# A change to a kernel

A Trainium2 kernel in raw Bass. Each change is traced through the code before it is run; then its result is given, and at the end why.

## The inputs

From the reference program:

~~~python
kernel_name = 'mk_macaron_d2_jaxref_r8_693ff9'
~~~

The reference program's inputs, by name, type and shape:

~~~text
L0_attn_hidden_states: float32 [4, 1024, 128]
L0_attn_in_proj_w: float32 [512, 128]
L0_attn_out_proj_w: float32 [128, 256]
L0_attn_conv_w_f: float32 [256, 4]
L0_attn_conv_b_f: float32 [256]
L0_attn_x_proj_w_f: float32 [40, 256]
L0_attn_dt_proj_w_f: float32 [256, 8]
L0_attn_dt_proj_b_f: float32 [256]
L0_attn_A_log_f: float32 [256, 16]
L0_attn_D_f: float32 [256]
L0_attn_conv_w_r: float32 [256, 4]
L0_attn_conv_b_r: float32 [256]
L0_attn_x_proj_w_r: float32 [40, 256]
L0_attn_dt_proj_w_r: float32 [256, 8]
L0_attn_dt_proj_b_r: float32 [256]
L0_attn_A_log_r: float32 [256, 16]
L0_attn_D_r: float32 [256]
L0_ffn_Wr1: float32 [128, 32]
L0_ffn_br1: float32 [32]
L0_ffn_Wr2: float32 [32, 8]
L0_ffn_br2: float32 [8]
L0_ffn_Ws1: float32 [128, 512]
L0_ffn_bs1: float32 [512]
L0_ffn_Ws2: float32 [512, 128]
L0_ffn_bs2: float32 [128]
L0_ffn_We1: float32 [8, 128, 512]
L0_ffn_be1: float32 [8, 512]
L0_ffn_We2: float32 [8, 512, 128]
L0_ffn_be2: float32 [8, 128]
L1_attn_w_in: float32 [384, 128]
L1_attn_b_in: float32 [384]
L1_attn_w_out: float32 [128, 128]
L1_attn_b_out: float32 [128]
L1_ffn_w1_w: float32 [512, 128]
L1_ffn_w1_s: float32 [512]
L1_ffn_w2_w: float32 [512, 128]
L1_ffn_w2_s: float32 [512]
L1_ffn_h1_w: float32 [512, 512]
L1_ffn_h1_s: float32 [512]
L1_ffn_h2_w: float32 [512, 512]
L1_ffn_h2_s: float32 [512]
L1_ffn_w3_w: float32 [128, 512]
L1_ffn_w3_s: float32 [128]
~~~

## The kernel

This version passes the check below. Parts that the changes do not touch are left out, as marked.

~~~python
from contextlib import ExitStack
import numpy as np
import concourse.bass as bass
from concourse import mybir
F32 = mybir.dt.float32
F32R = mybir.dt.float32r
ACT = mybir.ActivationFunctionType
ALU = mybir.AluOpType
AX = mybir.AxisListType.X
P = 128
NBATCH, SEQ = 4, 1024
TOKENS = NBATCH * SEQ
TILES = TOKENS // P
BLK = 512
# ... lines 15 to 20 left out
class Chain:
    def __init__(self, eng, sem, base=0):
        self.eng, self.sem, self.base, self.n = eng, sem, base, 0
    def step(self, ins):
        self.n += 1
        ins.then_inc(self.sem, 1)
        return ins
    def join(self):
        wait(self.eng, self.sem, self.base + self.n)
# ... lines 30 to 46 left out
def norm_stats(nc, dve, chain, x_tile, stats, mv, spare):
# ... lines 48 to 50 left out
    chain.step(last)
    chain.join()
# ... lines 53 to 56 left out
def moe_ffn(nc, tag, x, ident, w):
# ... lines 58 to 61 left out
    with ExitStack() as ctx:
# ... lines 63 to 108 left out
        s_cst = sem("cst")
        s_pre = sem("pre")
# ... lines 111 to 118 left out
        s_gch = sem("gch")
# ... lines 120 to 133 left out
        with nc.Block() as block:
            @block.sync
            def _(sp):
# ... lines 137 to 140 left out
                for n, (kind, j) in enumerate(pieces):
# ... lines 142 to 146 left out
            def _(pe):
                def up(b, par, j, first=False):
                    if first:
                        pe.wait_ge(s_wsp, 2 * j + 1)
                    for k in range(KC):
# ... lines 152 to 156 left out
                        c = slice(k * P, (k + 1) * P)
# ... lines 158 to 161 left out
                def down(b, par, j, first=False):
# ... lines 163 to 166 left out
                    for k in range(KC):
                        wait(pe, s_hl, NUP * b + KC * j + k + 1)
                        c = slice(k * P, (k + 1) * P)
# ... lines 170 to 232 left out
                pe.wait_ge(s_pre, 5)
# ... lines 234 to 245 left out
            def _(act):
# ... lines 247 to 289 left out
                act.wait_ge(s_pre, 5)
# ... lines 291 to 300 left out
            def _(dve):
# ... lines 302 to 396 left out
                def run_block(b, par, first=False):
                    ch = Chain(dve, s_gch, GATED + CHAIN * b)
# ... lines 399 to 437 left out
                ch = Chain(dve, s_gch)
                norm(0, ch)
                dve.wait_ge(s_small, 16 * 8)
                dve.tensor_copy(wr1h[:], wr1s[:]).then_inc(s_pre, 1)
                dve.tensor_copy(be2h[:], be2s[:]).then_inc(s_pre, 1)
                dve.tensor_copy(sel[:], sels[:]).then_inc(s_pre, 1)
                dve.wait_ge(s_pre, 2)
                dve.tensor_tensor(wr1l[:], wr1s[:], wr1h[:].bitcast(F32), ALU.subtract).then_inc(s_pre, 1)
                dve.tensor_tensor(be2l[:], be2s[:], be2h[:].bitcast(F32), ALU.subtract).then_inc(s_pre, 1)
# ... lines 447 to 461 left out
            def _(pool):
                def rstd_of(b):
                    wait(pool, s_mv, b + 1)
                    pool.tensor_tensor(veps[:], mv[:, :, 1], eps[:], ALU.add).then_inc(s_ve, 1)
                    wait(pool, s_ve, b + 1)
                    wait(pool, s_xn, b)
                    pool.tensor_tensor(rstd[:], veps[:], mhalf[:], ALU.pow).then_inc(s_rstd, 1)
# ... lines 469 to 474 left out
                def run_block(b, par):
                    exp_second(b)
                    rstd_of(b + 1)
# ... lines 478 to 487 left out
                pool.memset(mhalf[:], -0.5).then_inc(s_cst, 1)
                pool.memset(eps[:], EPS).then_inc(s_cst, 1)
                pool.wait_ge(s_cst, 2)
                rstd_of(0)
# ... lines 492 to 498 left out
def ternary_ffn(nc, tag, x, ident, w):
# ... lines 500 to 503 left out
    with ExitStack() as ctx:
# ... lines 505 to 525 left out
        s_cst = sem("cst")
        s_gch = sem("gch")
# ... lines 528 to 560 left out
        with nc.Block() as block:
# ... lines 562 to 569 left out
            def _(pe):
                def passes(out, piece, c, a, rhs_h, rhs_l, start, stop):
                    c = slice(c * P, (c + 1) * P)
# ... lines 573 to 701 left out
            def _(dve):
# ... lines 703 to 751 left out
                def pair(i, first=False):
                    ch = Chain(dve, s_gch, 2 + 2 * i)
# ... lines 754 to 763 left out
                ch = Chain(dve, s_gch)
# ... lines 765 to 777 left out
            def _(pool):
                def rstd_of(b):
                    wait(pool, s_mv, b + 1)
                    pool.tensor_tensor(veps[:], mv[:, :, 1], eps[:], ALU.add).then_inc(s_ve, 1)
                    wait(pool, s_ve, b + 1)
                    wait(pool, s_xn, b)
                    pool.tensor_tensor(rstd[:], veps[:], mhalf[:], ALU.pow).then_inc(s_rstd, 1)
                pool.memset(mhalf[:], -0.5).then_inc(s_cst, 1)
                pool.memset(eps[:], EPS).then_inc(s_cst, 1)
                pool.wait_ge(s_cst, 2)
                rstd_of(0)
                rstd_of(1)
                with pool.Fori(1, NPAIR + 1) as i:
                    rstd_of(2 * i)
                    rstd_of(2 * i + 1)
        ph.clear()
def mamba(nc, tag, x, ident, w):
# ... lines 795 to 798 left out
    NCH = SEQ // BLK
    TPS = SEQ // P
    PADW = 3
    PAIRS = NS * NCH
# ... lines 803 to 805 left out
    SILU = {0: 14, 1: 19}
# ... lines 807 to 810 left out
    def uses_of(stage, d):
# ... lines 812 to 819 left out
        if has_side(stage, d):
            uses.update({v: ("xproj", 0, c) for c, v in enumerate(XPROJ[d])})
            uses.update({v: ("dt", m % 2, m // 2) for m, v in enumerate(DTPROJ[d])})
        return uses
    def has_side(stage, d):
        return stage in ("first", "mid") or (stage, d) in (("pre", 1), ("last", 0))
    def has_scan(stage):
        return stage not in ("pre", "tail")
    HALVES = {"pre": [1], "first": [0, 1], "mid": [0, 1], "last": [0, 1], "tail": [0]}
    LIST = {st: [(d, v, u) for d in ds for v, u in sorted(uses_of(st, d).items())] for st, ds in HALVES.items()}
    COUNTED = {"O": lambda k: True, "D": lambda k: k in ("T", "out"), "A": lambda k: k not in ("T", "out")}
    def through(what, stage, i, d, v):
        n = lambda st: sum(COUNTED[what](u[0]) for _, _, u in LIST[st])
        base = 0
        if stage != "pre":
            base += n("pre")
        if stage in ("mid", "last", "tail"):
# ... lines 837 to 840 left out
    def all_halves(half, eng):
        half("pre", -1, 1)
# ... lines 843 to 852 left out
    with ExitStack() as ctx:
# ... lines 854 to 864 left out
        mhalf, one = sb("mhalf", [P, TILES]), sb("one", [P, 1])
        stats, mv = sb("stats", [P, TILES, 6]), sb("mv", [P, TILES, 2])
        veps, rstd = sb("veps", [P, TILES]), sb("rstd", [P, TILES])
        xn = sb("xn", [P, TPS, P])
# ... lines 869 to 888 left out
        s_cst, s_aexp, s_pre = sem("cst"), sem("aexp"), sem("pre")
        s_mv, s_ve, s_rstd = sem("mv"), sem("ve"), sem("rstd")
        s_gch = sem("gch")
# ... lines 892 to 908 left out
        def chunk(c):
            return slice(c * BLK, (c + 1) * BLK)
        with nc.Block() as block:
# ... lines 912 to 918 left out
            def _(pe):
                def rows(i, d, q):
                    n, c, _ = units[d][2 * q]
                    Q = (2 * i + d) * PAIRS + q
                    if q == 0:
                        wait(pe, s_bcs, 2 * i + d + 1)
                    wait(pe, s_bx, 2 * (Q - 1))
                    pe.matmul(Bp[:, q % 2, :], sel[:, n, :], bcs[:, d, chunk(c)], start=True, stop=True)\
                      .then_inc(s_B, 1)
                    wait(pe, s_cb, Q)
                    pe.matmul(Cp[:], sel[:, NS + n, :], bcs[:, d, chunk(c)], start=True, stop=True)\
                      .then_inc(s_C, 1)
                def o_use(stage, i, d, v, use):
# ... lines 932 to 939 left out
                    elif kind in ("x", "z"):
                        f = slice(part * P + (256 if kind == "z" else 0), (part + 1) * P + (256 if kind == "z" else 0))
# ... lines 942 to 967 left out
                def half(stage, i, d):
                    uses = uses_of(stage, d)
                    if (stage, d) == ("first", 0):
                        pe.wait_ge(s_pre, 4)
# ... lines 972 to 974 left out
                    for v in range(PAIRS):
                        if stage == "pre" and v == 4:
                            pe.wait_ge(s_pre, 2)
# ... lines 978 to 988 left out
            def _(act):
# ... lines 990 to 993 left out
                act.wait_ge(s_cst, 3)
# ... lines 995 to 1040 left out
                def copy_c(i, d, v):
                    Q = (2 * i + d) * PAIRS + v
                    wait(act, s_C, Q + 1)
                    wait(act, s_hc, 2 * (Q - RING) + 2)
# ... lines 1045 to 1051 left out
                def half(stage, i, d):
                    uses = uses_of(stage, d)
                    for v in range(PAIRS):
# ... lines 1055 to 1065 left out
                        if v == SILU[d] and has_side(stage, d):
# ... lines 1067 to 1069 left out
            def _(dve):
                def statistics(tiles, ch):
                    for t in tiles:
                        last = dve.bn_stats(stats[:, t, :], x[:, t * P:(t + 1) * P])
                    ch.step(last)
                    ch.join()
                    for t in tiles:
                        last = dve.bn_aggr(mv[:, t, :], stats[:, t, :])
                    last.then_inc(s_mv, 1)
                statistics(range(TPS), Chain(dve, s_gch))
                dve.wait_ge(s_cst, 3)
                dve.wait_ge(s_aexp, 2)
                dve.tensor_scalar(aneg[:], aneg[:], -1.0, None, ALU.mult).then_inc(s_pre, 1)
                dve.tensor_tensor(wil[:], wi[:], wih[:].bitcast(F32), ALU.subtract).then_inc(s_pre, 1)
                dve.wait_ge(s_sel, 32)
                for k in range(2):
                    dve.tensor_copy(sel[:, NS * k:NS * (k + 1), :], sels[k]).then_inc(s_pre, 1)
                dve.wait_ge(s_rstd, 1)
                CH_SIDE, CH_SKIP = HALF * TAPS - 1 + 1 + 4, 4
                def normalize(ii):
                    for t in range(TPS):
                        last = dve.tensor_scalar(xn[:, t, :], x[:, bass.ds((ii * TPS + t) * P, P)],
                                                 mv[:, bass.ds(ii * TPS + t, 1), 0:1].rearrange("p a b -> p (a b)"),
                                                 rstd[:, bass.ds(ii * TPS + t, 1)], ALU.subtract, ALU.mult)
                    last.then_inc(s_xn, 1)
                def conv(i, d, n, ch):
                    ii, e, k = side(i, d)
                    s, h = n // HALF, n % HALF
                    if n == 0:
                        wait(dve, s_Oa, through("A", *x_last(i, d)))
                    off = PADW - s if e == 0 else PADW + s
                    src = xpad[:, h, off:off + SEQ]
                    tap = convw[:, e, h, TAPS - 1 - s:TAPS - s]
                    if s == 0:
                        ins = dve.tensor_scalar(xs[:, e, h, :], src, tap, None, ALU.mult)
                    else:
                        ch.join()
                        ins = dve.scalar_tensor_tensor(xs[:, e, h, :], src, tap, xs[:, e, h, :], ALU.mult, ALU.add)
                    if n < HALF * TAPS - 1:
                        ch.step(ins)
                    else:
                        ins.then_inc(s_cv, 1)
                def x_last(i, d):
                    if isinstance(i, int):
                        if i <= 0:
                            return ("pre", -1, 1, 8) if (i, d) in ((-1, 1), (0, 0)) else ("first", 0, 1, 8)
                        return "mid", i - 1, 1, 8
                    return ("mid", i, 1, 8) if d == 1 else ("mid", i, -1, 0)
                def split_rows(stage, i, d, ch):
                    ii, e, k = side(i, d)
                    wait(dve, s_Oa, through("A", stage, i, d, XPROJ[d][1]))
                    ch.step(dve.tensor_copy(bcs[:, e, :], dbl[0:DBC, :]))
                    ch.join()
                    dve.tensor_tensor(bcs[32:64, e, :], dbl[32:64, :], bcs[32:64, e, :].bitcast(F32), ALU.subtract)\
                       .then_inc(s_bcs, 1)
                def softplus(i, d, use, ch):
                    kind, part, c = use
                    ii, e, k = side(i, d)
                    m = 2 * c + part
                    wait(dve, s_ln, 4 * k + m + 1)
                    ch.step(dve.scalar_tensor_tensor(co[:], uu[:], 1.0, ee[:], ALU.subtract, ALU.subtract))
                    ch.join()
                    wait(dve, s_sr, 4 * k + m + 1)
                    dve.tensor_tensor(dt[:, e, part, chunk(c)], rl[:, m % 2, :], co[:], ALU.subtract).then_inc(s_dt, 1)
                def skip(d, n, ch):
                    h, c = n % 2, n // 2
                    if d == 0:
                        ch.step(dve.tensor_scalar(ys[:, h, c, :], xs[:, 0, h, chunk(c)], vecs[:, 2, 0, h:h + 1],
                                                  None, ALU.mult))
                    else:
                        ch.step(dve.scalar_tensor_tensor(ys[:, h, c, :], xs[:, 1, h, chunk(c)],
                                                         vecs[:, 2, 1, h:h + 1], ys[:, h, c, :],
                                                         ALU.mult, ALU.add))
                def gate(i):
                    wait(dve, s_y, (2 * i + 2) * UNITS)
                    wait(dve, s_gch, 2 + CH_SIDE + (CH_SIDE + CH_SKIP) * (2 * i + 2)
                         - (CH_SIDE if i is NBATCH - 1 else 0))
                    for k in range(4):
                        c, h = k // 2, k % 2
                        dve.tensor_tensor(ys[:, h, c, :], ys[:, h, c, :], Y[:, 2 * c + h, :], ALU.add)\
                           .then_inc(s_ye, 1)
                    wait(dve, s_zs, i + 1)
                    for k in range(4):
                        c, h = k // 2, k % 2
                        wait(dve, s_ye, 4 * i + k + 1)
                        dve.tensor_tensor(ys[:, h, c, :], ys[:, h, c, :], zs[:, h, chunk(c)], ALU.mult)\
                           .then_inc(s_g, 1)
                def half(stage, i, d):
                    uses = uses_of(stage, d)
                    J = 2 * i + d
                    ch = Chain(dve, s_gch, 1 if stage == "pre" else 2 + CH_SIDE + (CH_SIDE + CH_SKIP) * J)
                    for v in range(PAIRS + 1):
                        if v == 0 and d == 1 and has_side(stage, d):
# ... lines 1163 to 1169 stand in the diff
                                n, c, h = units[d][g]
                                wait(dve, s_B, J * PAIRS + v + 1)
                                if g == 0:
                                    wait(dve, s_u, 4 * (J + 1))
                                dve.tensor_tensor(bx[:, g % RING, :], u[:, d, h, chunk(c)], Bp[:, v % 2, :],
                                                  ALU.mult).then_inc(s_bx, 1)
                                if g:
                                    scan(J, d, g - 1)
                            if v == PAIRS - 1:
                                scan(J, d, UNITS - 1)
                        if v == GATE and d == 0 and stage != "first":
                            gate(i - 1)
                        if has_side(stage, d):
                            if CONV[d] <= v < CONV[d] + HALF * TAPS:
                                conv(i, d, v - CONV[d], ch)
                            if v == XPROJ[d][1] + 2:
                                split_rows(stage, i, d, ch)
                            if v - 4 in uses and uses[v - 4][0] == "dt":
                                softplus(i, d, uses[v - 4], ch)
                        if has_scan(stage) and v == SKIP[d]:
                            if d == 1:
                                ch.join()
                            for n in range(4):
                                skip(d, n, ch)
                        if v - 2 in uses and uses[v - 2][0] == "T":
                            c = uses[v - 2][2]
                            wait(dve, s_xh, 2 * (i + 1) + c + 1)
                            dve.tensor_tensor(xl[:, chunk(c)], O[:], xh[:, chunk(c)].bitcast(F32), ALU.subtract)\
                               .then_inc(s_Od, 1)
                        if v - 2 in uses and uses[v - 2][0] == "out":
                            c = uses[v - 2][2]
                            wait(dve, s_O, through("O", stage, i, d, v - 2))
                            xb = x[:, bass.ds((i - 1) * SEQ + c * BLK, BLK)]
                            dve.tensor_tensor(xb, xb, O[:], ALU.add).then_inc(s_Od, 1)
                def scan(J, d, g):
                    n, c, h = units[d][g]
                    G = J * UNITS + g
                    wait(dve, s_dA, G + 1)
                    wait(dve, s_bx, G + 1)
                    wait(dve, s_hc, G - RING + 1)
                    s = g % RING
                    if c == (0 if d == 0 else NCH - 1):
                        init = 0.0
                    else:
                        wait(dve, s_scan, G - 1)
                        prev = (g - 2) % RING
                        init = H[:, prev, BLK - 1:BLK] if d == 0 else H[:, prev, 0:1]
                    if d == 0:
                        dve.tensor_tensor_scan(H[:, s, :], dA[:, g % ARING, :], bx[:, s, :], init, ALU.mult, ALU.add)\
                           .then_inc(s_scan, 1)
                    else:
                        dve.tensor_tensor_scan(H[:, s, ::-1], dA[:, g % ARING, ::-1], bx[:, s, ::-1], init,
                                               ALU.mult, ALU.add).then_inc(s_scan, 1)
                all_halves(half, dve)
            @block.gpsimd
            def _(pool):
                pool.memset(mhalf[:], -0.5).then_inc(s_cst, 1)
                pool.memset(one[:], 1.0).then_inc(s_cst, 1)
                pool.memset(xpad[:], 0.0).then_inc(s_cst, 1)
                pool.wait_ge(s_cst, 3)
                for n, t in enumerate((slice(0, TPS), slice(TPS, TILES))):
                    pool.wait_ge(s_mv, n + 1)
                    pool.tensor_scalar(veps[:, t], mv[:, t, 1], EPS, None, ALU.add).then_inc(s_ve, 1)
                    pool.wait_ge(s_ve, n + 1)
                    pool.tensor_tensor(rstd[:, t], veps[:, t], mhalf[:, t], ALU.pow).then_inc(s_rstd, 1)
                def half(stage, i, d):
                    uses = uses_of(stage, d)
                    ii, e, k = side(i, d)
                    J = 2 * i + d
                    for v in range(PAIRS + 1):
                        if v - 3 in uses and uses[v - 3][0] == "dt":
                            kind, part, c = uses[v - 3]
                            m = 2 * c + part
                            wait(pool, s_ln, 4 * k + m + 1)
                            pool.tensor_tensor(rl[:, m % 2, :], rl[:, m % 2, :], ln[:], ALU.add).then_inc(s_sr, 1)
                        if has_scan(stage) and v < PAIRS:
                            for g in (2 * v, 2 * v + 1):
                                G = J * UNITS + g
                                wait(pool, s_scan, G + 1)
                                wait(pool, s_cb, J * PAIRS + v + 1)
# ... lines 1250 to 1259 left out
def attention(nc, tag, x, ident, w):
    GROUPS, GH = 4, 4
    HD = 8
    ROWS = P // GH
    NCH, TPS = SEQ // BLK, SEQ // P
# ... lines 1265 to 1272 left out
    DIAG = [v for v, (c, kt) in enumerate(STEPS) if kt >= TPB * c]
    def slot_uses(stage, g):
# ... lines 1275 to 1278 left out
        if stage == "pre":
            uses.update({-7: ("xT", 0, 0, 0), -6: ("xT", 0, 0, 1), -5: ("Q", 0, 0, 0), -4: ("Q", 0, 0, 1),
                         -3: ("K", 0, 0, 0), -2: ("K", 0, 0, 1), -1: ("V", 0, 0, 0)})
# ... lines 1282 to 1287 left out
        if stage != "last" or g + 2 < GROUPS:
            rel, n = (g + 2) // GROUPS, (g + 2) % GROUPS
            uses.update({0: ("Q", rel, n, 0), 2: ("Q", rel, n, 1), 4: ("K", rel, n, 0), 5: ("K", rel, n, 1),
                         6: ("V", rel, n // 2, n % 2)})
        if stage != "last" or g + 1 < GROUPS:
            uses[7] = ("max", (g + 1) // GROUPS, (g + 1) % GROUPS, 0)
        if stage in ("mid", "last"):
# ... lines 1295 to 1298 left out
        if stage in ("first", "mid") and g == 1:
            uses[10], uses[11] = ("xT", 1, 0, 0), ("xT", 1, 0, 1)
        return uses
    SLOTS = {"pre": [-1], "first": [0, 1, 2, 3], "mid": [0, 1, 2, 3], "last": [0, 1, 2, 3], "tail": [0]}
    LIST = {st: [(g, v, u) for g in gs for v, u in sorted(slot_uses(st, g).items())]
            for st, gs in SLOTS.items()}
    def copies(stage, g, v):
        uses = slot_uses(stage, g)
        use = uses.get(v - 2) if v < 0 else uses.get({9: 0, 10: 2}.get(v))
        return use if use and use[0] == "Q" else None
    WEIGHT = {"M": lambda k: 1, "D": lambda k: k not in ("Q", "K", "oT"), "A": lambda k: k in ("Q", "K", "oT"),
              "C": lambda k: {"norm": 1, "O": 2}.get(k, 0)}
    def total(w, stage, keep=lambda g, v: True):
        return sum(int(WEIGHT[w](u[0])) for g, v, u in LIST[stage] if keep(g, v))
    def base(w, stage, i):
        if stage == "pre":
            return 0
        n = total(w, "pre")
# ... lines 1317 to 1320 left out
    def through(w, stage, i, g, v):
        if g >= SLOTS[stage][0]:
            return base(w, stage, i) + total(w, stage, lambda gg, vv: (gg, vv) <= (g, v))
        prev = {"first": "pre", "mid": "mid", "last": "mid", "tail": "last"}[stage]
        last = SLOTS[prev][-1]
        return base(w, stage, i) - total(w, prev, lambda gg, vv: gg == last and vv > v)
    def steps(stage):
        return range(-7, NT) if stage == "pre" else range(9) if stage == "tail" else range(NT)
    def use_before(stage, g, v, back):
        v -= back
        if v < 0 and stage != "pre":
# ... lines 1332 to 1336 left out
    def has_exp(stage):
        return stage not in ("pre", "tail")
    def has_max(stage, g):
        return stage != "tail" and not (stage == "last" and g + 1 == GROUPS)
    def all_slots(slot, eng):
        slot("pre", 0, -1)
# ... lines 1343 to 1350 left out
    with ExitStack() as ctx:
# ... lines 1352 to 1365 left out
        mhalf, zero = sb("mhalf", [P, TILES]), sb("zero", [P, TPB, GH])
        spare = sb("spare", [P, 4])
        stats, mv = sb("stats", [P, TILES, 6]), sb("mv", [P, TILES, 2])
        veps, rstd = sb("veps", [P, TILES]), sb("rstd", [P, TILES])
        xn = sb("xn", [P, TPS, P])
        xh, xl = sb("xh", [P, SEQ], F32R), sb("xl", [P, SEQ], F32R)
        qf, qh = sb("qf", [P, 2, BLK]), sb("qh", [P, 2, BLK], F32R)
        Q, K = sb("Q", [P, GROUPS * GH, SEQ], F32R), sb("K", [P, GROUPS, SEQ], F32R)
        V = sb("V", [P, TPS, GROUPS * GH, ROWS])
        mx, mx0, mxh = sb("mx", [P, 2, TPS, GH]), sb("mx0", [P, TPS - TPB, GH]), sb("mxh", [P, 2, TPB, GH], F32R)
        mt = sb("mt", [P, NCH, TPB, P])
# ... lines 1377 to 1379 left out
        on = sb("on", [P, TPS, P])
# ... lines 1381 to 1385 left out
        s_ld, s_cst, s_wh, s_pre = sem("ld"), sem("cst"), sem("wh"), sem("pre")
        s_mv, s_ve, s_rstd = sem("mv"), sem("ve"), sem("rstd")
        s_gch, s_pch = sem("gch"), sem("pch")
# ... lines 1389 to 1398 left out
        def chunk(c):
            return slice(c * BLK, (c + 1) * BLK)
        def tile(t):
            return slice(t * P, (t + 1) * P)
        def head(j):
            return slice(ROWS * j, ROWS * (j + 1))
        with nc.Block() as block:
# ... lines 1406 to 1410 left out
            def _(pe):
# ... lines 1412 to 1415 left out
                def max_unit(G, g, s):
# ... lines 1417 to 1422 left out
                    mm = pe.matmul(out, Q[:, g * GH + j, tile(t)], K[:, g, c * BLK:c * BLK + cols],
# ... lines 1424 to 1427 left out
                def exp_unit(stage, i, g, v, j):
# ... lines 1429 to 1435 left out
                    pe.matmul(W[:, 3 + u % 3, 0:BLK - r * P], K[:, g, tile(kt)],
                              Q[:, g * GH + j, c * BLK + r * P:(c + 1) * BLK],
                              start=True, stop=True).then_inc(s_T, 1)
                def value_step(G, g, v):
# ... lines 1440 to 1443 left out
                    for j in range(GH):
# ... lines 1445 to 1450 left out
                        pe.matmul(PV[head(j), r * P:], V[:, kt, g * GH + j, :], pt[:, u % PR, 0:BLK - r * P],
                                  start=kt == 0, stop=kt == TPB * (c + 1) - 1).then_inc(s_pv, 1)
                def m_use(stage, i, g, v, use):
# ... lines 1454 to 1457 left out
                    if kind in ("max", "norm", "xT", "oT"):
                        if kind == "max":
                            wait(pe, s_sp, 2 * G + c + 1)
                            src = [mt[:, c, t, :] for t in range(TPB)]
                        elif kind == "norm":
                            wait(pe, s_ov, 2 * G + c + 1)
                            src = [ov[:, c, tile(t)] for t in range(TPB)]
                        elif kind == "xT":
                            wait(pe, s_xn, i + rel + 1)
                            src = [xn[:, TPB * c + t, :] for t in range(TPB)]
                        else:
                            src = [on[:, TPB * c + t, :] for t in range(TPB)]
                        for t in range(TPB):
                            mm = pe.transpose(M[:, tile(t)], src[t], ident[:])
                    elif kind in ("Q", "K"):
                        k = n if kind == "Q" else GROUPS + n
                        mm = passes(M[:], wh[:, k, :], wl[:, k, :], xh[:, chunk(c)], xl[:, chunk(c)])
                    elif kind == "V":
                        f = slice(n * GV, (n + 1) * GV)
                        for t in range(TPB):
                            tt = tile(TPB * c + t)
                            mm = passes(M[:, t * GV:(t + 1) * GV], xh[:, tt], xl[:, tt],
                                        wvh[:, f], wvl[:, f])
                    else:
                        for t in range(TPB):
                            mm = pe.matmul(M[:, tile(t)], oT[:, c, tile(t)], wo[:], start=True, stop=True)
                    mm.then_inc(s_M, 1)
                def slot(stage, i, g):
                    G = i * GROUPS + g
                    uses = slot_uses(stage, g)
                    for v in steps(stage):
                        if v == -5:
                            pe.wait_ge(s_pre, 3)
                        for j in range(GH):
                            if has_exp(stage):
                                exp_unit(stage, i, g, v, j)
                            if has_max(stage, g) and v >= 0:
                                if v == 0 and j == 0:
                                    wait(pe, s_q, 2 * G + 4)
                                    wait(pe, s_st, 4 * G + 8)
                                max_unit(G + 1, (g + 1) % GROUPS, SPS * v + j)
                            if j == 1 and v > 0 and has_exp(stage):
                                value_step(G, g, v - 1)
                            if j == 1 and v == 0 and stage != "pre" and (stage, g) != ("first", 0):
                                value_step(G - 1, (g - 1) % GROUPS, NT - 1)
                        if v in uses:
                            m_use(stage, i, g, v, uses[v])
                all_slots(slot, pe)
            @block.scalar
            def _(act):
                act.wait_ge(s_ld, 16 * len(LOADS))
                act.activation(wh[:], wst[:], ACT.Copy).then_inc(s_wh, 1)
                act.activation(wvh[:], wvs[:], ACT.Copy).then_inc(s_wh, 1)
                def exp_unit(i, g, v, j):
                    c, kt = STEPS[v]
                    r = max(0, kt - TPB * c)
                    u = v * GH + j
                    n = (i * GROUPS + g) * NT * GH + u
                    wait(act, s_T, n + 1)
                    wait(act, s_pv, n - PR + 1)
                    act.activation(pt[:, u % PR, 0:BLK - r * P], W[:, 3 + u % 3, 0:BLK - r * P],
                                   ACT.Exp).then_inc(s_exp, 1)
                def take_out(stage, i, g, c):
                    G = i * GROUPS + g - c
                    wait(act, s_pv, (G * NT + (TPB if c == 0 else NT)) * GH)
                    if not (isinstance(G, int) and G == 0):
                        wait(act, s_M, through("M", stage, i, g - 1, 9 if c == 0 else 3))
                    act.activation(ov[:, c, :], PV[:], ACT.Copy).then_inc(s_ov, 1)
                def m_read(stage, i, g, v, use, j):
                    kind, rel, n, c = use
                    if kind in ("Q", "K") and j < 2:
                        G = (i + rel) * GROUPS + n
                        m, k = (c, n) if kind == "Q" else (2 + c, GROUPS + n)
                        if j == 0:
                            wait(act, s_M, through("M", stage, i, g, v))
                            wait(act, s_st, 4 * G + m - 1)
                            act.activation(qf[:, m % 2, :], M[:], ACT.Identity,
                                           bias=bsc[:, k:k + 1], scale=scale[:, k:k + 1])
                        else:
                            act.activation(qh[:, m % 2, :], M[:], ACT.Identity,
                                           bias=bsc[:, k:k + 1], scale=scale[:, k:k + 1]).then_inc(s_Ma, 1)
                    if kind in ("xT", "oT") and j == 0:
                        wait(act, s_M, through("M", stage, i, g, v))
                        if kind == "xT":
                            act.activation(xh[:, chunk(c)], M[:], ACT.Copy).then_inc(s_xh, 1)
                        else:
# ... lines 1544 to 1550 stand in the diff
                        wait(act, s_st, 4 * G + c + 1)
                    last = act.activation(Q[head(j), n * GH + j, chunk(c)], stk[head(j), c, :], ACT.Copy)
                    if j == GH - 1:
                        last.then_inc(s_q, 1)
# ... lines 1555 to 1561 stand in the diff
                            take_out(stage, i, g, 1)
                        for j in range(GH):
                            if has_exp(stage):
                                exp_unit(i, g, v, j)
                            before = use_before(stage, g, v, 1)
                            if before:
                                m_read(stage, i, before[1], before[2], before[0], j)
                            copied = copies(stage, g, v)
                            if copied:
                                queries(i, copied, j)
                all_slots(slot, act)
            @block.vector
            def _(dve):
                def statistics(tiles, ch):
                    for t in tiles:
                        last = dve.bn_stats(stats[:, t, :], x[:, tile(t)])
                    ch.step(last)
                    ch.join()
                    for t in tiles:
                        last = dve.bn_aggr(mv[:, t, :], stats[:, t, :])
                    last.then_inc(s_mv, 1)
                statistics(range(TPS), Chain(dve, s_gch))
                dve.wait_ge(s_ld, 16 * len(LOADS))
# ... lines 1585 to 1596 stand in the diff
                    n = G * NS + s
                    wait(dve, s_S, n + 1)
                    if s == 0:
                        wait(dve, s_sp, 2 * (G - 1))
                    last = c == t // TPB
                    dst = mx[:, g % 2, t, j:j + 1] if last else mx0[:, t - TPB, j:j + 1]
                    dve.tensor_reduce(dst, W[:, s % 3, 0:min(BLK, (t + 1) * P - c * BLK)], AX, ALU.max)\
                       .then_inc(s_max, 1)
                def both_chunks(G, g, t):
                    n = max(s for s in range(NS) if SU[s][0] == t)
                    wait(dve, s_max, G * NS + n + 1)
                    dve.tensor_tensor(mx[:, g % 2, t, :], mx[:, g % 2, t, :], mx0[:, t - TPB, :], ALU.max)\
                       .then_inc(s_mx, 1)
                def m_read(stage, i, g, v, use, ch, j):
                    kind, rel, n, c = use
                    if kind in ("Q", "K", "oT"):
                        return
                    last = None
                    if j == 0:
                        wait(dve, s_M, through("M", stage, i, g, v))
                    if kind == "xT" and j == 0:
                        wait(dve, s_xh, 2 * (i + rel) + c + 1)
                        last = dve.tensor_tensor(xl[:, chunk(c)], M[:], xh[:, chunk(c)].bitcast(F32), ALU.subtract)
                    if kind == "max" and j < 2:
                        for jj in (2 * j, 2 * j + 1):
                            q = Q[head(jj), n * GH + jj, chunk(c)]
                            ins = dve.tensor_tensor(q, q.bitcast(F32), M[head(jj), :], ALU.add)
                        if j == 1:
                            last = ins
                    if kind == "norm":
                        m4 = M[:].rearrange("p (t j r) -> p t j r", t=TPB, j=GH)
                        if j == 0:
                            ch.step(dve.reciprocal(rs[:], m4[:, :, :, HD]))
                        if j == 1:
                            ch.join()
                            out = on[:, TPB * c:TPB * (c + 1), n * GH * HD:(n + 1) * GH * HD]
                            last = dve.tensor_tensor(out.rearrange("p t (j d) -> p t j d", j=GH),
                                                     m4[:, :, :, 0:HD],
                                                     rs[:].unsqueeze(3).broadcast_to((P, TPB, GH, HD)), ALU.mult)
                    if kind == "V" and j == 0:
                        last = dve.tensor_tensor(V[:, TPB * c:TPB * (c + 1), n * 2 * GH:(n + 1) * 2 * GH, 0:VW],
                                                 M[:, 0:TPB * GV].rearrange("p (t h e) -> p t h e", t=TPB, e=VW),
                                                 vb[:, n * GV:(n + 1) * GV].rearrange("p (h e) -> p h e", e=VW)
                                                 .unsqueeze(1).broadcast_to((P, TPB, 2 * GH, VW)), ALU.add)
                    if kind == "O":
                        xb = x[:, bass.ds((i + rel) * SEQ + c * BLK, BLK)]
                        if j == 0:
                            ch.step(dve.tensor_tensor(att[:].rearrange("p (t f) -> p t f", t=TPB),
                                                      M[:].rearrange("p (t f) -> p t f", t=TPB),
                                                      bo[:].unsqueeze(1).broadcast_to((P, TPB, P)), ALU.add))
                        if j == 1:
                            ch.join()
                            ch.step(dve.scalar_tensor_tensor(pos[:], att[:], 0.0, xb, ALU.max, ALU.add))
                        if j == 2:
                            ch.join()
                            last = dve.scalar_tensor_tensor(xb, att[:], 0.0, pos[:], ALU.min, ALU.add)
                    if last is not None:
                        last.then_inc(s_Md, 1)
                def stack(stage, i, g, v, use):
                    kind, rel, n, c = use
                    G = (i + rel) * GROUPS + n
                    m, k = (c, n) if kind == "Q" else (2 + c, GROUPS + n)
                    wait(dve, s_Ma, through("A", stage, i, g, v))
                    if kind == "Q":
                        wait(dve, s_q, 2 * (G - 1) + c + 1)
                        out = stk[:, c, :]
                    else:
                        out = K[:, n, chunk(c)]
                    dve.scalar_tensor_tensor(out, qh[:, m % 2, :].bitcast(F32), low[:, k:k + 1],
                                             qf[:, m % 2, :], ALU.mult, ALU.add).then_inc(s_st, 1)
                def normalize(i):
                    for t in range(TPS):
                        last = dve.tensor_scalar(xn[:, t, :], x[:, bass.ds((i * TPS + t) * P, P)],
                                                 mv[:, bass.ds(i * TPS + t, 1), 0:1].rearrange("p a b -> p (a b)"),
                                                 rstd[:, bass.ds(i * TPS + t, 1)], ALU.subtract, ALU.mult)
                    last.then_inc(s_xn, 1)
                def slot(stage, i, g):
                    G = i * GROUPS + g
                    if g == SLOTS[stage][0]:
# ... lines 1676 to 1683 stand in the diff
                            if has_max(stage, g) and v >= 0:
                                max_unit(G + 1, (g + 1) % GROUPS, s)
                                if j == 0 and s and SU[s - 1][1] == 1:
                                    both_chunks(G + 1, (g + 1) % GROUPS, SU[s - 1][0])
                            if before:
                                m_read(stage, i, before[1], before[2], before[0], chain[0], j)
                        if before and before[0][0] in ("Q", "K"):
                            stack(stage, i, before[1], before[2], before[0])
                        if v == 8 and g == 1 and stage in ("first", "mid"):
                            if stage == "first":
                                dve.wait_ge(s_rstd, 2)
                            normalize(i + 1)
                    if has_max(stage, g):
                        both_chunks(G + 1, (g + 1) % GROUPS, TPS - 1)
                chain = [None]
                all_slots(slot, dve)
# ... lines 1700 to 1714 stand in the diff
                    else:
                        wait(pool, s_mx, (G + 1) * TPB)
                    if not (isinstance(G, int) and G == 0):
                        wait(pool, s_M, through("M", stage, i, slot - 1, 1 if c else 7))
                    src = mx[:, g % 2, TPB * c:TPB * (c + 1), :]
                    m4 = mt[:, c, :, :].rearrange("p t (j r) -> p t j r", j=GH)
                    pool.tensor_tensor(mxh[:, c, :, :], src, zero[:], ALU.add).then_inc(s_pch, 1)
                    wait(pool, s_pch, 2 * G + c + 1)
                    high = mxh[:, c, :, :].bitcast(F32)
                    pool.tensor_tensor(m4[:, :, :, 3 * HD], zero[:], high, ALU.subtract)
                    pool.tensor_tensor(m4[:, :, :, 3 * HD + 1], high, src, ALU.subtract).then_inc(s_sp, 1)
                def mask_step(i, g, v):
                    wait(pool, s_exp, ((i * GROUPS + g) * NT + v + 1) * GH)
                    pool.tensor_tensor(spare[:, DIAG.index(v) % 4:DIAG.index(v) % 4 + 1], zero[:, 0, 0:1], zero[:, 0, 0:1],
                                       ALU.add)
                    d = pt[:, (v % 2) * GH:(v % 2 + 1) * GH, 0:P]
                    pool.affine_select(out=d, in_=d, compare_op=ALU.is_ge, fill=0.0, base=0,
                                       pattern=[[0, GH], [1, P]], channel_multiplier=-1).then_inc(s_pm, 1)
                def slot(stage, i, g):
                    G = i * GROUPS + g
                    if has_exp(stage):
                        split_max(stage, i, g, G, g, 1)
                        for v in DIAG[:TPB]:
                            mask_step(i, g, v)
                    if has_max(stage, g):
                        split_max(stage, i, g, G + 1, (g + 1) % GROUPS, 0)
                    if has_exp(stage):
                        for v in DIAG[TPB:]:
                            mask_step(i, g, v)
                all_slots(slot, pool)
        ph.clear()
def macaron_program(nc, hidden, identity, out, moe, mam, tern, att):
    PAD = 2 * TPB
    with ExitStack() as ctx:
        x = ctx.enter_context(nc.sbuf_tensor("x", [P, (TILES + PAD) * P], F32))
        ident = ctx.enter_context(nc.sbuf_tensor("ident", [P, P], F32))
        s_load = ctx.enter_context(nc.semaphore("load"))
        s_store = ctx.enter_context(nc.semaphore("store"))
        x_tiles = x[:, 0:TOKENS].rearrange("p (t c) -> p t c", t=TILES)
        with nc.Block() as block:
            @block.sync
            def _(sp):
                sp.dma_start(x_tiles, hidden.rearrange("b (t p) c -> p (b t) c", p=P)).then_inc(s_load, 16)
                sp.dma_start(ident[:], identity).then_inc(s_load, 16)
                sp.wait_ge(s_load, 32)
            @block.gpsimd
            def _(pool):
                pool.memset(x[:, TOKENS:], 0.0)
        moe_ffn(nc, "m0", x, ident, moe)
        mamba(nc, "a0", x, ident, mam)
        moe_ffn(nc, "m1", x, ident, moe)
        ternary_ffn(nc, "t0", x, ident, tern)
        attention(nc, "a1", x, ident, att)
        ternary_ffn(nc, "t1", x, ident, tern)
        with nc.Block() as block:
            @block.sync
            def _(sp):
                sp.dma_start(out.rearrange("b (t p) c -> p (b t) c", p=P), x_tiles).then_inc(s_store, 16)
                sp.wait_ge(s_store, 16)
def stacked(a, parts):
    return a.reshape(parts, P, *a.shape[1:]).swapaxes(0, 1)
def moe_layout(inp):
    g = lambda n: inp["L0_ffn_" + n]
    E, H, HID = g("be2").shape[0], g("Wr1").shape[1], g("Ws1").shape[1]
    wr1, wr2, br1 = np.zeros((P, P), np.float32), np.zeros((P, E), np.float32), np.zeros((P, 1), np.float32)
    wr1[:, :H] = g("Wr1")
    wr2[:H] = g("Wr2")
    wr2[H] = g("br2")
    br1[:H, 0] = g("br1")
    br1[H] = 1
    b1 = np.concatenate([g("be1"), g("bs1")[None]])
    w2 = np.concatenate([g("We2"), g("Ws2")[None]])
    sel = np.zeros((2, E, E, P), np.float32)
    for e in range(E):
        sel[:, e, e] = 1
    return {
        "wr1": wr1, "wr2": wr2, "br1": br1,
        "b1": b1.reshape(E + 1, HID // P, P).transpose(2, 0, 1),
        "bs2": g("bs2").reshape(P, 1),
        "be2": np.concatenate([g("be2"), g("be2")]),
# ... lines 1795 to 1830 left out
def attention_layout(inp):
    g = lambda n: inp["L1_attn_" + n]
    w_in, b_in = g("w_in"), g("b_in")
    HEADS, HD, GH, ROWS = 16, 8, 4, 32
    GROUPS = HEADS // GH
# ... lines 1836 to 1875 left out
~~~

## The check

Each version is built for the chip and then run in the instruction-level simulator with its race detector on. The run must end, and the outputs must be finite and agree with the reference within bounds. A version can fail by a data race, a semaphore race, a deadlock, NaN or inf, wrong values, a read of memory that it has not written, or a refusal by the build. The simulator fills memory that was never written with NaN and refuses most reads of bytes that still belong to an earlier tile.

## Change 1, to the kernel above

~~~diff
--- before.py
+++ after.py
@@ -1163,7 +1163,7 @@
                             if stage == "first":
                                 dve.wait_ge(s_rstd, 2)
                             normalize(i + 1)
-                        if v == 0 and stage == "pre":
+                        if v == SILU[1] and stage == "pre":
                             statistics(range(TPS, TILES), ch)
                         if has_scan(stage) and v < PAIRS:
                             for g in (2 * v, 2 * v + 1):
@@ -1544,7 +1544,7 @@
                             act.activation(oT[:, c, :], M[:], ACT.Copy).then_inc(s_Ma, 1)
                 def queries(i, use, j):
                     if isinstance(i, int) and i == 0 and use[2] == 1 and j == 0:
-                        act.wait_ge(s_pre, 5)
+                        act.wait_ge(s_cst, 6)
                     kind, rel, n, c = use
                     G = (i + rel) * GROUPS + n
                     if j == 0:
@@ -1555,7 +1555,8 @@
                 def slot(stage, i, g):
                     for v in steps(stage):
                         if v == -5:
-                            act.wait_ge(s_pre, 4)
+                            act.wait_ge(s_pre, 1)
+                            act.wait_ge(s_cst, 3)
                         if v == 5 and has_exp(stage):
                             take_out(stage, i, g, 0)
                         if v == 1 and stage != "pre" and (stage, g) != ("first", 0):
@@ -1585,12 +1586,9 @@
                 dve.tensor_tensor(bsc[:], bias[:], scale[:], ALU.mult)
                 dve.tensor_copy(idr[:], ident[:])
                 dve.tensor_copy(mneg[:], mask[:]).then_inc(s_pre, 1)
-                statistics(range(TPS, TILES), Chain(dve, s_gch, 1))
                 dve.wait_ge(s_wh, 2)
                 dve.tensor_tensor(wl[:], wst[:], wh[:].bitcast(F32), ALU.subtract).then_inc(s_pre, 1)
                 dve.tensor_tensor(wvl[:], wvs[:], wvh[:].bitcast(F32), ALU.subtract).then_inc(s_pre, 1)
-                dve.memset(Q[:, 0:GH, :].bitcast(F32), 0.0).then_inc(s_pre, 1)
-                dve.wait_ge(s_cst, 4)
                 dve.wait_ge(s_rstd, 1)
                 def max_unit(G, g, s):
                     t, c, j = SU[s]
@@ -1676,8 +1674,11 @@
                         chain[0] = Chain(dve, s_gch, 2 + base("C", stage, i))
                     if stage == "pre":
                         normalize(0)
-                        dve.memset(Q[:, GH:, :].bitcast(F32), 0.0).then_inc(s_pre, 1)
                     for v in steps(stage):
+                        if v == -4:
+                            statistics(range(TPS, TILES), Chain(dve, s_gch, 1))
+                        if v == -1:
+                            dve.wait_ge(s_cst, 4)
                         before = use_before(stage, g, v, 1)
                         for j in range(GH):
                             s = SPS * v + j
@@ -1700,15 +1701,20 @@
             @block.gpsimd
             def _(pool):
                 pool.memset(mhalf[:], -0.5).then_inc(s_cst, 1)
-                pool.memset(V[:], 0.0).then_inc(s_cst, 1)
-                pool.memset(mt[:], 0.0).then_inc(s_cst, 1)
                 pool.memset(zero[:], 0.0).then_inc(s_cst, 1)
-                pool.wait_ge(s_cst, 4)
-                for n, t in enumerate((slice(0, TPS), slice(TPS, TILES))):
+                pool.wait_ge(s_cst, 2)
+                def rstd_of(n, t):
                     pool.wait_ge(s_mv, n + 1)
                     pool.tensor_scalar(veps[:, t], mv[:, t, 1], EPS, None, ALU.add).then_inc(s_ve, 1)
                     pool.wait_ge(s_ve, n + 1)
                     pool.tensor_tensor(rstd[:, t], veps[:, t], mhalf[:, t], ALU.pow).then_inc(s_rstd, 1)
+                rstd_of(0, slice(0, TPS))
+                pool.memset(Q[:, 0:GH, :].bitcast(F32), 0.0).then_inc(s_cst, 1)
+                pool.memset(V[:], 0.0).then_inc(s_cst, 1)
+                pool.memset(mt[:], 0.0).then_inc(s_cst, 1)
+                pool.memset(Q[:, GH:, :].bitcast(F32), 0.0).then_inc(s_cst, 1)
+                rstd_of(1, slice(TPS, TILES))
+                pool.wait_ge(s_cst, 6)
                 def split_max(stage, i, slot, G, g, c):
                     if c == 0:
                         wait(pool, s_max, G * NS + TPB * GH)
~~~

### Trace

**Step 1. The hunks.**
- Hunk 1 (mamba, DVE `half`): the second `statistics(range(TPS, TILES), ch)` moves from v=0 to v=`SILU[1]`=19 of stage "pre". It touches `stats`, `mv`, `s_gch`, `s_mv`.
- Hunk 2 (attention, ACT `queries`): `act.wait_ge(s_pre, 5)` becomes `act.wait_ge(s_cst, 6)`.
- Hunk 3 (ACT `slot`, v=-5): `s_pre` 4 becomes `s_pre` 1 plus `s_cst` 3.
- Hunk 4 (DVE prologue): the second statistics, the memset of `Q[:, 0:GH, :]` and the wait for `s_cst` 4 are removed.
- Hunk 5 (DVE `slot`): the memset of `Q[:, GH:, :]` is removed; statistics are added at v=-4 and the wait for `s_cst` 4 at v=-1.
- Hunk 6 (Pool): the order becomes mhalf, zero, rstd_of(0), Q low, V, mt, Q high, rstd_of(1), then a wait for `s_cst` 6.

**Step 2. Hunk 1, the chain count.** In "pre" the chain is `Chain(dve, s_gch, 1)`. Before, statistics raised `s_gch` to 2 and the convolution steps followed. Now the convolution steps come first. `join` waits for `self.base + self.n`, the chain's base plus the number of steps already issued on this chain, so moving a step within the chain changes no meaning. The total in "pre" stays CH_SIDE + 1, and the next chain's base `2 + CH_SIDE + ...` with J=0 still equals 1 + 1 + CH_SIDE. The constant in `gate` still agrees.

**Step 3. Hunk 1, is v=19 reached, and can Pool block DVE?** ACT runs its own `if v == SILU[d] and has_side(stage, d)` in `range(PAIRS)`, and `has_side("pre", 1)` is true. The value is one that the passing code visits; DVE's range is one longer.

Pool waits for `s_mv` 2 before its `half`, and there it makes `s_sr`. DVE waits for `s_sr` in `softplus` at v = dt slot + 4. Could that come before v=19, so that DVE waits for Pool and Pool for DVE? The values of `DTPROJ[1]` are left out. The data flow bounds them: the dt projection uses the x projection, which by the names uses the activated `xs`, made by ACT at v=19. ACT is FIFO, so its `ln` work for a dt slot must come after its v=19. Pool handles `ln` at slot + 3 and DVE at slot + 4, so the slot is about 16 or later and `softplus` comes at 20 or later. Statistics stand at the head of v=19. No cycle shows, though the slot numbers themselves are unseen.

**Step 4. Hunk 1, consumers of the later rstd.** `normalize(0)` at v=0 reads `mv` and `rstd` of tiles 0 to 7 after `s_rstd` 1. The next `normalize` is in "first", d=1, behind `dve.wait_ge(s_rstd, 2)`, and by DVE program order statistics come earlier. `x` tiles 8 to 31 are written by "out" only later, on DVE itself.

**Step 5. Attention, `s_cst` in its new order.** Pool increments: mhalf 1, zero 2, Q low 3, V 4, mt 5, Q high 6. All come from one engine. The Trainium skill's tensor-engine page calls GPSIMD strict FIFO per Q7, and its GPSIMD page has an instruction complete only when all eight cores signal. A core's part of memset k therefore ends before its part of memset k+1, and the count k means that the first k are done. `pool.wait_ge(s_cst, 2)` covers mhalf before `rstd_of(0)`.

**Step 6. `s_pre` in its new order.** The remaining increments are mneg 1, wl 2, wvl 3. PE's `pe.wait_ge(s_pre, 3)` at v=-5 still means wvl. ACT at v=-5 needs `bsc` for its Q reads from v=-4. `bsc` is written two instructions before mneg on the same FIFO engine, so `s_pre` 1 covers it; `scale` is a load awaited by `act.wait_ge(s_ld, ...)`. No visible wait for `s_pre` 4 or 5 is left in attention. Lines 1412 to 1450 are partly unseen.

**Step 7. Zeroed Q against its writers.** Group 0: `copies` at v=-3 and -2 gives uses -5 and -4, so ACT writes `Q[head(j), j, ...]` at v=-3 and later. It has passed `s_cst` 3 at v=-5, which is Q low.

Group 1: with stage "pre", g=-1, use 0 is `("Q", 0, 1, 0)`, copied at v=9, and use 2 at v=10. There `i` is the integer 0 and `use[2]` is 1, so j=0 waits for `s_cst` 6, Q high included. Groups 2 and 3 are copied in "first", later on ACT. Does a write of group 1 to 3 come earlier? Pre's `max` use names n=0, so DVE adds only into group 0. None does.

**Step 8. Zeroed Q against its readers.** PE's `max_unit` at v=0 reads all partitions of group 0 after `wait(pe, s_q, 2 * G + 4)`, G=-1, so 2. Pool's memset leads to ACT through `s_cst` 3, and ACT leads to PE through `s_q`. In "first", g=0, the wait is 4, which ACT gives only after `s_cst` 6. DVE's add into Q follows `s_M` of PE's max transposes, issued after that wait. The memset is no longer on DVE's own queue, but this path orders it. The operand is an SBUF memset with the same `.bitcast(F32)` as before; GPSIMD may write SBUF.

**Step 9. V, mt, zero.** DVE adds into V at v=0, since V's pre use is at -1 and `use_before` goes back 1. The wait for `s_cst` 4 at v=-1 stands before it, and 4 includes V. The next V use, 6, is later. `mt` and `zero` are used by Pool's `split_max`, behind `pool.wait_ge(s_cst, 6)`; PE reads `mt` after `s_sp`.

**Step 10. Deadlock in attention.** DVE: statistics 0, `s_mv` 1, `s_wh` 2, then `s_rstd` 1, which needs `s_cst` 2 (mhalf and zero), `s_mv` 1 and Pool's own `s_ve` 1. `normalize(0)` gives `s_xn`. v=-6 and -5 read the two xT uses, waiting for `s_M` and `s_xh`; ACT does those copies at its v=-6 and -5. At v=-5 ACT waits for `s_cst` 3, produced after rstd_of(0) and before rstd_of(1), hence independent of `s_mv` 2. DVE then runs statistics at v=-4, where its own join needs `s_gch` 2: base 1 plus one step. Pool's rstd_of(1) gets `s_mv` 2 and continues to `split_max`. The waits point forward everywhere.

**Step 11. Chains and second statistics here.** `chain[0]` has base 2 in "pre". The visible pre uses are xT, Q, K, V and max, none with a C weight, so it makes no step before the separate chain reaches 2. `normalize(1)` in "first" waits for `s_rstd` 2. `mv` and `veps` slices of tiles 8 to 31 do not meet those of tiles 0 to 7.

**Step 12. Weighing.** No fault was found. The riskiest access is Pool's memset of `Q[:, GH:, :]` beside ACT's copies of group 1, closed by `act.wait_ge(s_cst, 6)`. The largest residue is the unseen dt slot in mamba, where a value below 15 would hang, but the data flow forbids it. The forecast is a pass.

Verdict before the run: it passes the check (chance of passing: 88 in 100).

### Result

The version passed the check.

## Why change 1 passed

A near version deadlocked:

~~~text
DeadlockException: Deadlock detected!
simulate(): machine quiescent with 30 timeline(s) still parked — deadlock:
  core 0 I-21676: parked on SemWait { wait: SyncWait { sync_type: semaphore, id: 252, ant_name: Some("a1_Ma"), wait_mode: sem_ge_imm, wait_value: Some(2), wait_reg: None }, receive_overhead_ns: 29 }
  core 0 I-27459: parked on SemWait { wait: SyncWait { sync_type: semaphore, id: 253, ant_name: Some("a1_st"), wait_mode: sem_ge_imm, wait_value: Some(1), wait_reg: None }, receive_overhead_ns: 8 }
[cut]
~~~

From that version to this one:

~~~diff
--- before.py
+++ after.py
@@ -1677,5 +1677,5 @@
                     for v in steps(stage):
                         if v == -4:
-                            statistics(range(TPS, TILES), chain[0])
+                            statistics(range(TPS, TILES), Chain(dve, s_gch, 1))
                         if v == -1:
                             dve.wait_ge(s_cst, 4)
~~~

The place most easily broken is the moved statistics in attention. Its chain steps `s_gch` once and then `join` waits for `self.base + self.n`. The prologue's `statistics(range(TPS), Chain(dve, s_gch))` has raised `s_gch` to 1. The line `statistics(range(TPS, TILES), Chain(dve, s_gch, 1))` therefore steps to 2 and waits for 2, which its own step supplies.

The near version passes `chain[0]`, built as `Chain(dve, s_gch, 2 + base("C", stage, i))`. In "pre" `base` returns 0, so its join waits for 3 while only 2 increments exist, and DVE stops at v=-4 before the first `stack`.

The message shows what follows. `a1_st` stays below 1, which fits ACT's `wait(act, s_st, 4 * G + c + 1)` in `queries` for group 0. At v=-3 that wait precedes the j=1 read that would raise `s_Ma` to 2, so another timeline parks on `a1_Ma` at 2, likely PE, whose wait lies in left-out lines. The printed part of the message does not name the `s_gch` wait; that it is the root follows from the single differing line.

The deciding rule comes from the code: a chain's base must equal the increments made on its semaphore before the chain's first step.

On a chip. No chip run of this version is shown, and a pass in the simulator leaves that open.

The trace in hindsight. The forecast was right. Step 10 decided it: "its own join needs `s_gch` 2: base 1 plus one step". The recount agrees, one increment from the prologue and one here. Step 11 adds that no use in "pre" carries a C weight, so the later base of 2 also holds.

Step 12 ranked the Q memset as riskiest, although the near version broke at the chain base; that access is nonetheless closed by `act.wait_ge(s_cst, 6)`. Step 3 rested on left-out `DTPROJ` values and bounded them by data flow; the pass settles that doubt for the simulator. Step 6 rested partly on unseen PE lines.

To carry over. When a block that steps and joins a counting chain is moved between scopes, recompute the chain's base from the increments already made on that semaphore; a base that assumes the moved step is already done makes the join wait for a count nobody supplies.
